# A change to a kernel

A Trainium2 kernel in raw Bass. Each change is traced through the code before it is run; then its result is given, and at the end why.

## The inputs

From the reference program:

~~~python
kernel_name = 'mk_adj_preln_d1_adj_r2_369c6d'
~~~

The reference program's inputs, by name, type and shape:

~~~text
x: float32 [64, 128, 128]
adj: float32 [64, 128, 128]
L0_gnn_w_se: float32 [3, 128]
L0_gnn_b_se: float32 [3]
L0_gnn_conv1_w: float32 [128, 128, 1]
L0_gnn_bn1_g: float32 [128]
L0_gnn_bn1_b: float32 [128]
L0_gnn_bn1_m: float32 [128]
L0_gnn_bn1_v: float32 [128]
L0_gnn_conv2_w: float32 [128, 128, 17]
L0_gnn_bn2_g: float32 [128]
L0_gnn_bn2_b: float32 [128]
L0_gnn_bn2_m: float32 [128]
L0_gnn_bn2_v: float32 [128]
L0_gnn_w_msg: float32 [128, 128]
L0_gnn_b_msg: float32 [128]
L0_gnn_w_ih: float32 [384, 256]
L0_gnn_b_ih: float32 [384]
L0_gnn_w_hh: float32 [384, 128]
L0_gnn_b_hh: float32 [384]
~~~

## The kernel

This version passes the check below. Parts that the changes do not touch are left out, as marked.

~~~python
from contextlib import ExitStack
import concourse.bass as bass
from concourse import mybir
F32 = mybir.dt.float32
F32R = mybir.dt.float32r
ALU = mybir.AluOpType
ACT = mybir.ActivationFunctionType
P = 128
NB = 64
GB = 8
NG = NB // GB
GW = GB * P
NCH = 2
# ... lines 14 to 31 left out
NBLK = NT + 10
SUBS = [
    [BB, BB + 1, BB + 2, BB + 3, W16], [BA, BA + 1, BA + 2, BA + 3, W16], [BC, BC + 1, BC + 2, BC + 3],
    [AB, AB + 1, AB + 2, AB + 3, W16], [AA, AA + 1, AA + 2, AA + 3, W16], [AC, AC + 1, AC + 2, AC + 3],
    [CB, CB + 1, CB + 2, CB + 3], [CA, CA + 1, CA + 2, CA + 3], [CC, CC + 1, CC + 2, CC + 3],
]
MW = P + 4
SLOT = 32
KD = 16
(G1, G2, B1, B2, M1, M2, V1, V2, BIR, BIZ, BIN, BHR, BHZ, BHN,
 SC1, SC2, C1B, C2B, HR, HZ, HN, HALVES) = range(22)
NPAR = 14
def gnn_kernel(nc, x_first, x_nm, x_t, adj_t, w_in, w_conv, w_gate, par_in, row_in, bias_in, ln_rows, slot_rows, out):
    ctx = ExitStack()
    with ctx:
        def sb(name, shape, dt=F32):
            return ctx.enter_context(nc.sbuf_tensor(name, shape, dt))
        def sem(name):
            return ctx.enter_context(nc.semaphore(name))
        ident = sb("ident", [P, P])
        idle = sb("idle", [P, CW], F32R)
        par = sb("par", [P, 24])
        neg_half = sb("neg_half", [P, GB])
        right_rows = sb("right_rows", [P, 2, CW], F32R)
        row_hi = right_rows[0:33, 1, 0:3 * MW]
        row = sb("row", [P, 3 * MW], F32R)
        ones = sb("ones", [P, P], F32R)
        bias = sb("bias", [P, MW])
        wt_hi = sb("wt_hi", [P, NBLK, P], F32R)
        wt_lo = sb("wt_lo", [P, NBLK, P], F32R)
        w_a = sb("w_a", [P, P + MW])
        xin = sb("xin", [P, GB, P])
        stats = sb("stats", [P, GB, 6])
        mv = sb("mv", [P, GB, 2])
        vpe = sb("vpe", [P, GB])
        rstd = sb("rstd", [P, GB])
        nmr = sb("nmr", [P, GB])
        scale = sb("scale", [P, 2, GB])
        hf = [sb(f"hf{i}", [P, GW]) for i in range(2)]
# ... lines 71 to 77 stand in the diff
        vtu = sb("vtu", [P, 2, 2, VN, GB])
        v_hi = sb("v_hi", [P, 9, VPAD, GB], F32R)
        v_lo = sb("v_lo", [P, 9, VPAD, GB], F32R)
# ... lines 81 to 86 stand in the diff
        ssq = sb("ssq", [P, GB, 3])
        sq = sb("sq", [P, GB])
        slots = sb("slots", [P, 2, GB, SLOT], F32R)
        turned = sb("turned", [P, GB, SLOT], F32R)
        rows = sb("rows", [P, 4, P], F32R)
        msg = sb("msg", [P, GB, P])
        mask = sb("mask", [P, GB, P])
        aff = sb("aff", [P, GB, P])
        n_hi = sb("n_hi", [P, P, GB], F32R)
        n_lo = sb("n_lo", [P, P, GB], F32R)
        xts = [sb(f"xt{i}", [P, GW]) for i in range(3)]
        hn = xts[2][:].rearrange("p (j c) -> p j c", c=P)
        gn = [sb(f"gn{c}", [P, CW]) for c in range(NCH)]
        gate = sb("gate", [P, 8, CW])
        gr, gz, gd, ob = ([gate[:, 2 * i + c, :] for c in range(NCH)] for i in range(4))
        early = gate[:].rearrange("p k n -> p (k n)")
        w2 = sb("w2", [P, TAPS, P])
        col_ln = w2[:, 0:2 * GB, :].rearrange("p (k j) c -> p k (j c)", k=2)
        wg = early[:, 0:9 * P].rearrange("p (k c) -> p k c", c=P)
        fb = early[:, 9 * P:17 * P].rearrange("p (k c) -> p k c", c=P)
        fbb = early[:, 17 * P:21 * P].rearrange("p (k c) -> p k c", c=P)
        fab = early[:, 21 * P:29 * P].rearrange("p (k r c) -> p k r c", r=2, c=P)
        ps = ctx.enter_context(nc.psum_tensor("ps", [P, 8, CW], F32))
        x_landed, xh_landed, xa_landed, wa_landed, w2a_landed, w2b_landed, wg_landed, par_landed, row_landed, bias_landed, mask_landed = (
            sem("x_landed"), sem("xh_landed"), sem("xa_landed"), sem("wa_landed"), sem("w2a_landed"), sem("w2b_landed"),
            sem("wg_landed"), sem("par_landed"), sem("row_landed"), sem("bias_landed"), sem("mask_landed"))
        xt_landed = [sem(f"xt_landed{i}") for i in range(3)]
        rows_stored, col_landed = sem("rows_stored"), sem("col_landed")
        out_stored = [sem(f"out_stored{c}") for c in range(NCH)]
        pair_landed = [sem(f"pair_landed{r}") for r in range(2)]
        pair_summed = [sem(f"pair_summed{r}") for r in range(2)]
        out_filled = sem("out_filled")
        out_added = [sem(f"out_added{c}") for c in range(NCH)]
        idle_set = sem("idle_set")
        pool_set, ident_ready, pool_par, par_ready, row_ready, pads_set = (
            sem("pool_set"), sem("ident_ready"), sem("pool_par"), sem("par_ready"), sem("row_ready"),
            sem("pads_set"))
        row_split, sums_ready, wt_hi_ready, wt_lo_ready = (
            sem("row_split"), sem("sums_ready"), sem("wt_hi_ready"), sem("wt_lo_ready"))
# ... lines 126 to 128 left out
        half_stats, mv_first, vpe_first, rstd_first, hn_first, h_hi_first = (
            sem("half_stats"), sem("mv_first"), sem("vpe_first"), sem("rstd_first"), sem("hn_first"), sem("h_hi_first"))
        ht_ps, hf_ready, hg_ready, h_lo_ready = (
            sem("ht_ps"), sem("hf_ready"), sem("hg_ready"), sem("h_lo_ready"))
        conv1_ps, c_ready, u_ready, vtb_ready, vtu_ready = (
            sem("conv1_ps"), sem("c_ready"), sem("u_ready"), sem("vtb_ready"), sem("vtu_ready"))
# ... lines 135 to 155 left out
        BY_TRANSPOSE = 1
# ... lines 157 to 195 left out
        def distances(engine, g):
            engine.wait_ge(s_ready, 2 * g + 2)
            if g <= BY_TRANSPOSE + 1:
                upto(engine, rows_ps, g)
            else:
                engine.wait_ge(turned_ready, g - 1 - BY_TRANSPOSE)
# ... lines 202 to 230 left out
        def _(sp):
# ... lines 232 to 250 left out
            def factor_loads(g):
                done = g - 1 - BY_TRANSPOSE
# ... lines 253 to 281 left out
            for g in range(1, NG):
                if g > BY_TRANSPOSE:
# ... lines 284 to 305 left out
        def _(pool):
# ... lines 307 to 357 left out
            pool.wait_ge(row_split, 2)
# ... lines 359 to 361 left out
            pool.tensor_tensor(row[32:33, :], row_raw[32:33, :], row_hi[32:33, :], ALU.subtract).then_inc(row_split, 1)
# ... lines 363 to 365 left out
            pool.wait_ge(row_split, 3)
# ... lines 367 to 370 left out
                if g + 1 < NG:
                    ln_scale(g + 1)
                    pool.wait_ge(scale_ready, g)
                distances(pool, g)
                pool.wait_ge(out_filled, 16 * g)
                for c in range(NCH):
                    pool.wait_ge(out_ready, NCH * (g - 1) + c + 1)
                    pool.dma_start(out[g - 1, :, cols(c)], ob[c], accum_op=ALU.add).then_inc(out_added[c], 16)
        @block.scalar
        def _(act):
            act.dma_start(par[:, 0:NPAR], par_in).then_inc(par_landed, 16)
            act.dma_start(row_raw[0:1, :], row_in).then_inc(row_landed, 16)
            act.dma_start(row_raw[32:33, :], row_in).then_inc(row_landed, 16)
            def lot_high(n):
                source, first, count = LOTS[n]
                if n == 0:
                    act.wait_ge(wa_landed, 16)
                elif n == 1:
                    act.wait_ge(w2b_landed, 16)
                elif n == 2:
                    act.wait_ge(sums_ready, 3)
                elif n == 5:
                    act.wait_ge(pair_summed[0], 16)
                elif n == 6:
                    act.wait_ge(w2a_landed, 16)
                elif n == 8:
                    act.wait_ge(pair_summed[1], 16)
                elif n == 11:
                    act.wait_ge(wg_landed, 16)
                act.activation(wt_hi[:, first:first + count, :], source, ACT.Copy).then_inc(wt_hi_ready, 1)
            def ln_rows_first(g, tiles):
                act.wait_ge(rstd_ready, g + 1)
                upto(act, ht_ps, NCH * g)
                for j in tiles:
                    last = act.activation(hn[:, j, :], xin[:, j, :], ACT.Identity, bias=nmr[:, j:j + 1],
                                          scale=rstd[:, j:j + 1])
                if j == GB - 1:
                    last.then_inc(hn_ready, NCH)
            def h_rows_first():
# ... lines 410 to 415 stand in the diff
                    act.activation(hf[0][:, cols(c)], bank(src), ACT.Relu).then_inc(hf_ready, 1)
            def by_graphs(g, c, src):
                upto(act, msg_ps, g)
                act.activation(hg[:, :, c * HALF:(c + 1) * HALF], bank(src).rearrange("p (n b) -> p b n", b=GB),
                               ACT.Relu).then_inc(hg_ready, 1)
            def h_high(g, c):
                act.wait_ge(hf_ready, NCH * g + c + 1)
                upto(act, z_ps, NCH * (g - 2) + c + 1)
                act.activation(h_hi[g % 2][:, cols(c)], hf[g % 2][:, cols(c)], ACT.Copy).then_inc(h_hi_ready, 1)
            def graphs_of(g, c):
                act.wait_ge(msg_ps, g)
                act.activation(hg[:, :, c * HALF:(c + 1) * HALF],
                               hf[g % 2][:, cols(c)].rearrange("p (n b) -> p b n", b=GB),
                               ACT.Copy).then_inc(hg_ready, 1)
            def h_rows(g, c, src):
                act.wait_ge(ht_ps, NCH * g + c + 1)
                upto(act, diff_ready, NCH * (g - 2) + c + 1)
                upto(act, z_ps, NCH * (g - 2) + c + 1)
                act.activation(h_hi[g % 2][:, cols(c)], bank(src), ACT.Relu)
                act.activation(hf[g % 2][:, cols(c)], bank(src), ACT.Relu).then_inc(hf_ready, 1)
            def conv1_rows(g, c, src):
                act.wait_ge(conv1_ps, NCH * g + c + 1)
                if c == 0:
                    upto(act, u_ready, g)
                    upto(act, v_lob_ready, 2 * g)
                act.activation(cp[:, 4 + c * HALF:4 + (c + 1) * HALF, :],
                               bank(src).rearrange("p (n b) -> p n b", b=GB), ACT.Relu,
                               bias=par[:, C1B:C1B + 1], scale=par[:, SC1:SC1 + 1]).then_inc(c_ready, 1)
            def v_high_b(g, part):
                if part == 0:
                    act.wait_ge(c_ready, NCH * g + NCH)
                    upto(act, conv2_ps, 9 * g)
                    act.activation(v_hi[:, 0, 1:1 + VN, :], cp[:, every(3, VN, 4), :],
                                   ACT.Copy).then_inc(v_hib_ready, 1)
                    return
                act.wait_ge(vtb_ready, 2 * g + 2)
                act.activation(v_hi[:, 1:3, 1:1 + VN, :], vtb[:], ACT.Copy).then_inc(v_hib_ready, 1)
            def v_high_u(g, part):
                hi = v_hi[:, 3:9].rearrange("p (u v) l b -> p u v l b", v=3)
                if part == 0:
                    act.wait_ge(u_ready, g + 1)
                    upto(act, conv2_ps, 9 * g)
                    act.activation(hi[:, :, 0, 1:1 + VN, :], u[:, :, every(1, VN), :],
                                   ACT.Copy).then_inc(v_hiu_ready, 1)
                    return
                act.wait_ge(vtu_ready, 2 * g + 2)
                for i in range(2):
                    act.activation(hi[:, i, 1:3, 1:1 + VN, :], vtu[:, i], ACT.Copy).then_inc(v_hiu_ready, 1)
# ... lines 464 to 472 left out
            def messages(g, first=0):
                act.wait_ge(msg_ps, g + 1)
                upto(act, slots_ready, g)
                both = ps[:, first:first + 3, 0:3 * MW].rearrange("p k (b d) -> p k b d", d=MW)
                act.activation(s_sb[:, 0:6, :].rearrange("p (k b) d -> p k b d", b=3), both[:, 0:2, :, P:MW],
                               ACT.Copy).then_inc(s_ready, 1)
                act.activation(s_sb[:, 6:8, :], both[:, 2, 0:2, P:MW], ACT.Copy).then_inc(s_ready, 1)
                if g == 0:
                    slots_first(0)
                upto(act, nmp_ps, NCH * g)
                act.activation(msg[:, 0:6, :].rearrange("p (k b) d -> p k b d", b=3), both[:, 0:2, :, 0:P],
                               ACT.Relu).then_inc(msg_ready, 1)
                act.activation(msg[:, 6:8, :], both[:, 2, 0:2, 0:P], ACT.Relu).then_inc(msg_ready, 1)
# ... lines 486 to 512 left out
            def exponent(g):
# ... lines 514 to 517 left out
                if g > BY_TRANSPOSE:
# ... lines 519 to 525 left out
            def n_high(g, c, src):
                act.wait_ge(nmp_ps, NCH * g + c + 1)
                upto(act, z_ps, NCH * g)
                act.activation(n_hi[:, :, 4 * c:4 * c + 4], bank(src).rearrange("p (b n) -> p n b", n=P),
# ... lines 530 to 535 left out
                act.wait_ge(ghn_ps, NCH * g + c + 1)
                upto(act, out_ready, NCH * (g - 1) + c + 1)
                act.activation(gn[c][:], bank(3), ACT.Identity, bias=par[:, HN:HN + 1],
                               scale=0.5).then_inc(ghn_ready, 1)
            def reset_rows(g, c):
                act.wait_ge(r_ps, NCH * g + c + 1)
                upto(act, rg_ready, NCH * (g - 1) + c + 1)
                act.activation(gr[c], bank(4), ACT.Tanh, bias=par[:, HR:HR + 1], scale=0.5).then_inc(r_ready, 1)
            def update_rows(g, c):
                act.wait_ge(z_ps, NCH * g + c + 1)
                upto(act, zd_ready, NCH * (g - 1) + c + 1)
                act.activation(gz[c], bank(6), ACT.Tanh, bias=par[:, HZ:HZ + 1], scale=0.5).then_inc(z_ready, 1)
            def part_ghn(p):
                act.wait_ge(ghn_ps, LAST + p)
                act.wait_ge(out_ready, LAST - 1)
                act.activation(part_of(gn, p), part_bank(p, 0), ACT.Identity, bias=par[:, HN:HN + 1],
                               scale=0.5).then_inc(ghn_ready, 1)
            def part_reset(p):
                act.wait_ge(r_ps, LAST + p)
                act.activation(part_of(gr, p), part_bank(p, 1), ACT.Tanh, bias=par[:, HR:HR + 1],
                               scale=0.5).then_inc(r_ready, 1)
            def part_update(p):
                act.wait_ge(z_ps, LAST + p)
                act.activation(part_of(gz, p), part_bank(p, 3), ACT.Tanh, bias=par[:, HZ:HZ + 1],
                               scale=0.5).then_inc(z_ready, 1)
                act.wait_ge(diff_ready, LAST - 1)
                act.wait_ge(z_ready, LAST + p)
                act.activation(hf[0][:, PART_COLS[p]], part_of(gz, p), ACT.Identity, bias=par[:, HALVES:HALVES + 1],
                               scale=-0.5).then_inc(stay_ready, 1)
            def part_candidate(p):
                act.wait_ge(v_ready, LAST + p)
                act.activation(part_of(gn, p), part_of(gn, p), ACT.Tanh,
                               bias=par[:, BIN:BIN + 1]).then_inc(cand_ready, 1)
            def candidate(g, c):
                act.wait_ge(v_ready, NCH * g + c + 1)
                act.activation(gn[c][:], gn[c][:], ACT.Tanh, bias=par[:, BIN:BIN + 1]).then_inc(cand_ready, 1)
            act.wait_ge(row_landed, 32)
            act.wait_ge(row_ready, 2)
            act.activation(row[0:1, :], row_raw[0:1, :], ACT.Copy).then_inc(row_split, 1)
            act.activation(row_hi[32:33, :], row_raw[32:33, :], ACT.Copy).then_inc(row_split, 1)
# ... lines 576 to 602 stand in the diff
            lot_high(11)
            factor_rows(0)
            lot_high(12)
            exponent(0)
            m_shared(0, 2)
            n_high(0, 0, 5)
            n_high(0, 1, 7)
            act.wait_ge(pool_par, 8)
            ghn_rows(0, 0)
            xc_high(0)
            reset_rows(0, 0)
            update_rows(0, 0)
            ln_rows_first(1, range(4, GB))
            candidate(0, 0)
            h_rows(1, 0, 0)
            h_rows(1, 1, 1)
            by_graphs(1, 0, 0)
            by_graphs(1, 1, 1)
            conv1_rows(1, 0, 2)
            conv1_rows(1, 1, 7)
            ghn_rows(0, 1)
            v_high_b(1, 0)
            v_high_b(1, 1)
            messages(1)
            v_high_u(1, 0)
            v_high_u(1, 1)
            reset_rows(0, 1)
            for g in range(1, NG):
                ahead = g + 1 < NG
                update_rows(g - 1, 1)
                if g == 1:
                    m_shared(g, 0)
                candidate(g - 1, 1)
                if g > 1:
                    m_shared(g, 0)
                if g <= BY_TRANSPOSE:
                    factor_rows(g)
                    exponent(g)
                    m_shared(g, 1)
# ... lines 642 to 657 left out
                if g > BY_TRANSPOSE:
# ... lines 659 to 665 left out
                if ahead:
                    conv1_rows(g + 1, 0, 0)
                    conv1_rows(g + 1, 1, 7 if g <= BY_TRANSPOSE else 1)
                    v_high_b(g + 1, 0)
                    v_high_b(g + 1, 1)
                if ahead:
# ... lines 672 to 675 left out
                    v_high_u(g + 1, 0)
                    v_high_u(g + 1, 1)
# ... lines 678 to 692 left out
        def _(dve):
# ... lines 694 to 733 left out
            def h_low(g, c):
# ... lines 735 to 739 left out
                dve.tensor_tensor(h_lo[g % 2][:, cols(c)], hf[g % 2][:, cols(c)], h_hi[g % 2][:, cols(c)],
                                  ALU.subtract).then_inc(h_lo_ready, 1)
# ... lines 742 to 756 left out
            def h_low_first(c, src):
                dve.wait_ge(h_hi_first, c + 1)
                dve.scalar_tensor_tensor(out=h_lo[0][:, cols(c)], in0=bank(src), scalar=0.0,
                                         in1=h_hi[0][:, cols(c)], op0=ALU.max,
                                         op1=ALU.subtract).then_inc(h_lo_ready, 1)
            def level1(g):
                dve.wait_ge(c_ready, NCH * g + NCH)
                upto(dve, v_lou_ready, 3 * g)
                n = UPAD - 1
                dve.tensor_tensor(u[:, 0, 0:n, :], cp[:, every(0, n), :], cp[:, every(1, n), :], ALU.subtract)
                dve.tensor_tensor(u[:, 1, 0:n, :], cp[:, every(2, n), :], cp[:, every(1, n), :],
                                  ALU.subtract).then_inc(u_ready, 1)
            def level2_b(g, i):
                if i == 0:
                    dve.wait_ge(c_ready, NCH * g + NCH)
                    upto(dve, v_lob_ready, 2 * g)
                dve.tensor_tensor(vtb[:, i], cp[:, every(1 + 4 * i, VN, 4), :], cp[:, every(3, VN, 4), :],
                                  ALU.subtract).then_inc(vtb_ready, 1)
            def level2_u(g):
                dve.wait_ge(u_ready, g + 1)
                odd = u[:, :, every(1, VN), :]
                dve.tensor_tensor(vtu[:, :, 0], u[:, :, every(0, VN), :], odd, ALU.subtract).then_inc(vtu_ready, 1)
                dve.tensor_tensor(vtu[:, :, 1], u[:, :, every(2, VN), :], odd, ALU.subtract).then_inc(vtu_ready, 1)
            def v_low_b(g, part):
                upto(dve, conv2_ps, 9 * g)
                dve.wait_ge(v_hib_ready, 2 * g + 1 + part)
                if part:
                    dve.tensor_tensor(v_lo[:, 1:3, 1:1 + VN, :], vtb[:], v_hi[:, 1:3, 1:1 + VN, :],
                                      ALU.subtract).then_inc(v_lob_ready, 1)
                    return
                dve.tensor_tensor(v_lo[:, 0, 1:1 + VN, :], cp[:, every(3, VN, 4), :], v_hi[:, 0, 1:1 + VN, :],
                                  ALU.subtract).then_inc(v_lob_ready, 1)
            def v_low_u(g, part):
                hi = v_hi[:, 3:9].rearrange("p (u v) l b -> p u v l b", v=3)
                lo = v_lo[:, 3:9].rearrange("p (u v) l b -> p u v l b", v=3)
                dve.wait_ge(v_hiu_ready, 3 * g + 1 + part)
                if part == 0:
                    dve.tensor_tensor(lo[:, :, 0, 1:1 + VN, :], u[:, :, every(1, VN), :], hi[:, :, 0, 1:1 + VN, :],
                                      ALU.subtract).then_inc(v_lou_ready, 1)
                else:
                    i = part - 1
                    dve.tensor_tensor(lo[:, i, 1:3, 1:1 + VN, :], vtu[:, i], hi[:, i, 1:3, 1:1 + VN, :],
                                      ALU.subtract).then_inc(v_lou_ready, 1)
            def join_b(g, t):
                if t == 0:
                    dve.wait_ge(mbs_ready, 3 * g + 1)
                    upto(dve, y_ready, 7 * (g - 1) + 1)
                dve.wait_ge(conv2_ps, 9 * g + 2 + t)
                dve.scalar_tensor_tensor(out=mb[:, :, t, :], in0=quarter(1 + t), scalar=par[:, SC2:SC2 + 1],
# ... lines 806 to 811 stand in the diff
                dve.tensor_tensor(y[:].rearrange("p (j s b) -> p j s b", s=2, b=GB),
                                  hf[g % 2][:].rearrange("p (j s b) -> p j s b", s=2, b=GB),
                                  mb[:].rearrange("p l t b -> p (l t) b").unsqueeze(2).broadcast_to(
                                      [P, HALF, 2, GB]), ALU.add).then_inc(y_ready, 1)
            def y_at(s):
                return y[:].rearrange("p (l t s b) -> p l t s b", t=2, s=2, b=GB)[:, :, :, s, :]
            def add_shared(g, s):
                dve.wait_ge(mbs_ready, 3 * g + 2 + s)
                dve.wait_ge(y_ready, 7 * g + 1)
                dve.tensor_tensor(y_at(s), y_at(s),
                                  mbs[1 + s][:].rearrange("p (l b) -> p l b", b=GB).unsqueeze(2).broadcast_to(
                                      [P, QUART, 2, GB]), ALU.add).then_inc(y_ready, 1)
            def join_y(g, s, t):
                dve.wait_ge(conv2_ps, 9 * g + 3 * (1 + s) + 2 + t)
                dve.wait_ge(y_ready, 7 * g + 2 + 3 * s)
                at = y_at(s)[:, :, t, :]
                dve.scalar_tensor_tensor(out=at, in0=quarter(1 + t), scalar=par[:, SC2:SC2 + 1], in1=at,
                                         op0=ALU.mult, op1=ALU.add).then_inc(y_ready, 1)
            def xc_low(g, c):
                dve.wait_ge(xc_hi_ready, NCH * g + c + 1)
                upto(dve, z_ps, NCH * (g - 1) + c + 1)
                dve.scalar_tensor_tensor(out=xc_lo[:, cols(c)], in0=y[:, cols(c)], scalar=0.0, in1=xc_hi[:, cols(c)],
                                         op0=ALU.max, op1=ALU.subtract).then_inc(xc_lo_ready, 1)
            def raw_messages(g):
                dve.wait_ge(msg_ps, g + 1)
                dve.wait_ge(bias_landed, 16)
                dve.wait_ge(slots_ready, g)
                both = ps[:, 0:3, 0:3 * MW].rearrange("p k (b d) -> p k b d", d=MW)
                to = s_sb[:, 0:6, :].rearrange("p (k b) d -> p k b d", b=3)
                dve.tensor_tensor(to, both[:, 0:2, :, P:MW],
                                  bias[:, P:MW].unsqueeze(1).unsqueeze(1).broadcast_to([P, 2, 3, MW - P]),
                                  ALU.add).then_inc(s_ready, 1)
                dve.tensor_tensor(s_sb[:, 6:8, :], both[:, 2, 0:2, P:MW],
                                  bias[:, P:MW].unsqueeze(1).broadcast_to([P, 2, MW - P]), ALU.add).then_inc(s_ready, 1)
                dve.wait_ge(nmp_ps, NCH * g)
                to = msg[:, 0:6, :].rearrange("p (k b) d -> p k b d", b=3)
                dve.tensor_tensor(to, both[:, 0:2, :, 0:P],
                                  bias[:, 0:P].unsqueeze(1).unsqueeze(1).broadcast_to([P, 2, 3, P]),
                                  ALU.add).then_inc(raw_ready, 1)
                dve.tensor_tensor(msg[:, 6:8, :], both[:, 2, 0:2, 0:P],
# ... lines 852 to 857 left out
            def n_low(g, c, src):
# ... lines 859 to 861 left out
                dve.tensor_tensor(n_lo[:, :, bs], bank(src).rearrange("p (b n) -> p n b", n=P), n_hi[:, :, bs],
# ... lines 863 to 871 left out
            def turn(g):
                done = g - 1 - BY_TRANSPOSE
# ... lines 874 to 939 left out
            dve.memset(idle[:].bitcast(F32), 0.0).then_inc(idle_set, 1)
            dve.memset(cp[:, 0:4, :], 0.0).then_inc(pads_set, 1)
            dve.memset(cp[:, 4 + P:CPAD, :], 0.0).then_inc(pads_set, 1)
            for v in (v_hi, v_lo):
                dve.memset(v[:, :, 0:1, :].bitcast(F32), 0.0).then_inc(pads_set, 1)
                dve.memset(v[:, :, 1 + VN:VPAD, :].bitcast(F32), 0.0).then_inc(pads_set, 1)
            dve.wait_ge(xh_landed, 16)
            for j in range(4):
                last = stats_of(0, j)
            last.then_inc(half_stats, 1)
            dve.wait_ge(half_stats, 1)
            some_moments(slice(0, 4))
            ln_first(0, slice(0, 4))
            dve.wait_ge(x_landed, 16)
            for j in range(4, GB):
                last = stats_of(0, j)
            last.then_inc(stats_ready, 1)
            dve.wait_ge(stats_ready, 1)
            some_moments(slice(4, GB))
            ln_first(1, slice(4, GB))
            dve.wait_ge(rstd_first, 1)
            hn_rows_first(slice(0, 4))
            dve.wait_ge(rstd_first, 2)
            offset(slice(6, GB))
            hn_rows_first(slice(4, 6))
            lot_low(0)
            dve.wait_ge(w2a_landed, 16)
            dve.tensor_tensor(fb[:, 0:4, :], w2[:, 0:8:2, :], w2[:, 1:8:2, :], ALU.add).then_inc(sums_ready, 1)
            h_low_first(0, 6)
            h_low_first(1, 7)
            dve.wait_ge(w2b_landed, 16)
            dve.tensor_tensor(fb[:, 4:8, :], w2[:, 8:16:2, :], w2[:, 9:16:2, :], ALU.add).then_inc(sums_ready, 1)
            dve.wait_ge(sums_ready, 2)
            dve.tensor_tensor(fbb, fb[:, 0:8:2, :], fb[:, 1:8:2, :], ALU.add).then_inc(sums_ready, 1)
            dve.wait_ge(pads_set, 6)
            dve.wait_ge(c_ready, NCH)
            dve.tensor_copy(v_hi[:, 0, 1:1 + VN, :], cp[:, every(3, VN, 4), :]).then_inc(v_hib_ready, 1)
            lot_low(1)
            v_low_b(0, 0)
# ... lines 979 to 995 stand in the diff
            slots_low_first(1)
            lot_low(8)
            add_h(0)
            add_shared(0, 0)
            join_y(0, 0, 0)
            lot_low(9)
            join_y(0, 0, 1)
            lot_low(10)
            masked(0, 0)
            masked(0, 1)
            lot_low(11)
            add_shared(0, 1)
            lot_low(12)
            ln_stats(1, range(0, 4))
            n_low(0, 0, 5)
            n_low(0, 1, 7)
            join_y(0, 1, 0)
            join_y(0, 1, 1)
            ln_stats(1, range(4, GB))
            dve.wait_ge(stats_ready, 2)
            dve.wait_ge(hn_ready, NCH)
            some_moments(slice(0, GB))
            ln_first(2, slice(0, GB))
            xc_low(0, 0)
            xc_low(0, 1)
            ln_stats(2, range(0, 4))
            dve.wait_ge(rstd_first, 3)
            offset(slice(4, GB))
            dve.wait_ge(ht_ps, NCH)
            hn_rows_first(slice(0, 4))
            reset(0, 0)
            ln_stats(2, range(4, GB))
            change(0, 0)
            h_low(1, 0)
            h_low(1, 1)
            put_out(0, 0)
            moments(2)
            level2_b(1, 0)
            level2_b(1, 1)
            level1(1)
            v_low_b(1, 0)
            v_low_b(1, 1)
            level2_u(1)
            for part in range(3):
                v_low_u(1, part)
            reset(0, 1)
            for g in range(1, NG):
# ... lines 1043 to 1054 left out
                if g <= BY_TRANSPOSE:
# ... lines 1056 to 1066 left out
                if g <= BY_TRANSPOSE:
# ... lines 1068 to 1070 left out
                if g <= BY_TRANSPOSE:
# ... lines 1072 to 1091 left out
                if g > BY_TRANSPOSE:
# ... lines 1093 to 1096 left out
                if ahead:
                    level2_b(g + 1, 0)
                    level2_b(g + 1, 1)
                    level1(g + 1)
                    v_low_b(g + 1, 0)
                    v_low_b(g + 1, 1)
                if ahead:
                    reset(g, 0)
                    level2_u(g + 1)
                    update(g, 0)
                    raw_messages(g + 1)
                    for part in range(3):
                        v_low_u(g + 1, part)
# ... lines 1110 to 1129 left out
        def _(pe):
# ... lines 1131 to 1136 left out
                    pe.wait_ge(hn_first, c + 1)
                    if c:
                        pe.wait_ge(hn_ready, NCH)
                elif g == 1 and c == 0:
                    pe.wait_ge(hn_first, 3)
                else:
                    pe.wait_ge(hn_ready, NCH * g + c + 1)
                if g == 1:
                    if c == 0:
                        pe.wait_ge(mbs_ready, 3)
                    else:
                        pe.wait_ge(y_ready, 6)
                for j in range(4):
                    last = pe.transpose(ps[:, dst, j * P:(j + 1) * P], hn[:, 4 * c + j, :], ident[:])
                last.then_inc(ht_ps, 1)
            def conv1(g, c, dst):
                pe.wait_ge(h_lo_ready, NCH * g + c + 1)
                if c == 0:
                    if g == 1:
                        pe.wait_ge(y_ready, 7)
                    else:
                        upto(pe, mbs_ready, 3 * g)
                elif dst == 1:
                    pe.wait_ge(y_ready, 7 * g)
                else:
                    upto(pe, n_lo_ready, NCH * g)
                three(bank(dst), CONV1, h_hi[g % 2][:, cols(c)], h_lo[g % 2][:, cols(c)], True,
                      True).then_inc(conv1_ps, 1)
            def conv1_first(c, dst):
                h, low = h_hi[0][:, cols(c)], h_lo[0][:, cols(c)]
                pe.wait_ge(h_hi_first, c + 1)
                pe.wait_ge(wt_hi_ready, 1)
                pe.matmul(bank(dst), wt_hi[:, CONV1, :], h, start=True, stop=False)
                pe.wait_ge(wt_lo_ready, 1)
                pe.matmul(bank(dst), wt_lo[:, CONV1, :], h, start=False, stop=False)
                pe.wait_ge(h_lo_ready, c + 1)
                pe.matmul(bank(dst), wt_hi[:, CONV1, :], low, start=False, stop=True).then_inc(conv1_ps, 1)
            COUNTS = (3, 3, 2)
            def message_biases(first):
                for k, count in enumerate(COUNTS):
                    pe.matmul(ps[:, first + k, 0:count * MW], ones[:], row[:, 0:count * MW], start=True, stop=False)
            def messages(g, first=0):
                pe.wait_ge(c_ready, NCH * g + (NCH if g > BY_TRANSPOSE + 1 else 1))
                pe.wait_ge(hg_ready, NCH * g + NCH)
                upto(pe, y_ready, 7 * g)
                biased = g <= BY_MATMUL
                if g and biased:
                    message_biases(first)
                for k, count in enumerate(COUNTS):
                    for i in range(count):
                        last = pe.matmul(ps[:, first + k, i * MW:(i + 1) * MW], hg[:, 3 * k + i, :], w_a[:, P:P + MW],
                                         start=not biased, stop=not biased or i == count - 1)
                last.then_inc(msg_ps, 1)
            def factor_transposes(g):
                pe.wait_ge(slots_ready, g + 1)
                pe.wait_ge(c_ready, NCH * g + NCH)
                for k in range(4):
                    side, q = k % 2, k // 2
                    src = slots[:, side, 4 * q:4 * q + 4, :].rearrange("p b s -> p (b s)").bitcast(F32)
                    last = pe.transpose(ps[:, 7, k * P:(k + 1) * P], src, ident[:])
                last.then_inc(rows_ps, 1)
            def distance(g):
                if g > BY_TRANSPOSE:
                    pe.wait_ge(rows_landed, 80 * (g - BY_TRANSPOSE))
                    pe.wait_ge(v_ready, NCH * g)
                    pe.wait_ge(n_lo_ready, NCH * g)
                    for q in range(2):
                        last = pe.matmul(bank(5 + 2 * q), rows[:, 2 * q, :], right_rows[:, q, :], start=True, stop=True)
                    last.then_inc(dist_ps, 1)
                    return
                pe.wait_ge(rows_ready, g + 1)
                if g == 0:
                    pe.wait_ge(msg_ready, 2)
                upto(pe, v_ready, NCH * g)
                upto(pe, z_ready, NCH * g)
                for q in range(2):
                    for i in range(4):
                        rs = slice(SLOT * i, SLOT * i + KD)
                        last = pe.matmul(ps[:, 3 + i, q * P:(q + 1) * P], rows[rs, 2 * q, :], rows[rs, 2 * q + 1, :],
                                         start=True, stop=True)
                last.then_inc(dist_ps, 1)
            def gather(g, c, dst):
                pe.wait_ge(a_ready, NCH * g + c + 1)
                if c == 0:
                    pe.wait_ge(msg_ready, 2 * g + 2)
# ... lines 1222 to 1225 left out
            def sub_conv_first(q):
# ... lines 1227 to 1230 left out
                if i == 0:
                    pe.wait_ge(v_hib_ready, 1 + min(v, 1))
                    if v == 0:
                        pe.wait_ge(c_ready, 1)
# ... lines 1235 to 1280 left out
            def gates_h(g, c, ahead):
                h = (h_hi[g % 2][:, cols(c)], h_lo[g % 2][:, cols(c)])
                if c == 0 and g > BY_TRANSPOSE:
# ... lines 1284 to 1299 left out
            def n_last(g, c):
                return c == 0 and g > BY_TRANSPOSE
# ... lines 1302 to 1351 left out
                h = (h_hi[1][:, PART_COLS[p]], h_lo[1][:, PART_COLS[p]])
                if p == 1:
                    pe.wait_ge(ghn_ready, LAST)
                else:
                    pe.wait_ge(mbs_ready, 3 * NG)
                    pe.wait_ge(y_ready, 7 * NG)
                    pe.wait_ge(n_lo_ready, NCH * NG)
                three(part_bank(p, 0), HH(N), *h, True, True).then_inc(ghn_ps, 1)
            def part_inputs(p):
                first = HALF + (p - 1) * QUART
                nm = [n[:, first:first + QUART, :] for n in (n_hi, n_lo)]
                xc = (xc_hi[:, PART_COLS[p]], xc_lo[:, PART_COLS[p]])
                return nm, xc
            def part_gate(p, gate_no, dst, done):
                h = (h_hi[1][:, PART_COLS[p]], h_lo[1][:, PART_COLS[p]])
                nm, xc = part_inputs(p)
                if p == 1:
                    pe.wait_ge(z_ready if gate_no == Z else r_ready, LAST)
                three(part_bank(p, dst), HH(gate_no), *h, True, False)
                three(part_bank(p, dst), IH(gate_no, 1), *nm, False, False)
                pe.wait_ge(xc_lo_ready, NCH * NG)
                three(part_bank(p, dst), IH(gate_no, 0), *xc, False, True).then_inc(done, 1)
            def part_n(p):
                nm, xc = part_inputs(p)
                if p == 1:
                    pe.wait_ge(v_ready, LAST)
                three(part_bank(p, 2), IH(N, 1), *nm, True, False)
                three(part_bank(p, 2), IH(N, 0), *xc, False, True).then_inc(gin_ps, 1)
            def keep_busy(count):
                for _ in range(count):
                    pe.matmul(bank(1), idle[:, 0:P], idle[:], start=True, stop=True)
            pe.wait_ge(idle_set, 1)
            keep_busy(16)
            pe.wait_ge(ident_ready, 1)
            h_transpose(0, 0, 6)
            keep_busy(1)
            h_transpose(0, 1, 7)
            conv1_first(0, 0)
            conv1_first(1, 2)
# ... lines 1391 to 1401 stand in the diff
            factor_transposes(0)
            sub_conv_first(6)
            distance(0)
            sub_conv_first(7)
            sub_conv_first(8)
            gather(0, 0, 5)
            gather(0, 1, 7)
            gates_h(0, 0, True)
            gates_n(0, 0)
            gates_xc_first()
            gates_h(0, 1, True)
            h_transpose(1, 0, 0)
            h_transpose(1, 1, 1)
            gates_n(0, 1)
            conv1(1, 0, 2)
            conv1(1, 1, 7)
            xc_reset(0, 1)
            messages(1)
            xc_rest(0, 1)
            for g in range(1, NG):
                ahead = g + 1 < NG
                sub_conv(g, 0)
                sub_conv(g, 1)
                sub_conv(g, 2)
                if g <= BY_TRANSPOSE:
                    factor_transposes(g)
                sub_conv(g, 3)
                if g <= BY_TRANSPOSE:
                    distance(g)
                sub_conv(g, 4)
                sub_conv(g, 5)
                if g <= BY_TRANSPOSE:
                    gather(g, 0, 5)
                sub_conv(g, 6)
                if g <= BY_TRANSPOSE:
                    gather(g, 1, 7)
                sub_conv(g, 7)
                if g > BY_TRANSPOSE:
                    distance(g)
                sub_conv(g, 8)
                gates_h(g, 0, ahead)
                if g > BY_TRANSPOSE:
                    gather(g, 0, 5)
                    gather(g, 1, 7)
                if ahead:
                    conv1(g + 1, 0, 0)
                    conv1(g + 1, 1, 7 if g <= BY_TRANSPOSE else 1)
                if g <= BY_TRANSPOSE:
# ... lines 1450 to 1454 left out
                if ahead:
                    gates_h(g, 1, ahead)
                    messages(g + 1)
# ... lines 1458 to 1471 left out
def kernel(**inputs):
# ... lines 1473 to 1496 left out
    arrays["bias_in"] = np.broadcast_to(one, (P, MW))
# ... lines 1498 to 1507 left out
~~~

## The check

Each version is built for the chip and then run in the instruction-level simulator with its race detector on. The run must end, and the outputs must be finite and agree with the reference within bounds. A version can fail by a data race, a semaphore race, a deadlock, NaN or inf, wrong values, a read of memory that it has not written, or a refusal by the build. The simulator fills memory that was never written with NaN and refuses most reads of bytes that still belong to an earlier tile. The race detector takes semaphore waits and drains, with what follows from them, as order. Queue order serves between TensorE's matmuls and transposes, except in the row-tile case below; on another engine it does not order a compute instruction's write after an earlier compute instruction's read, whatever the distance. It also counts as data races, when nothing orders them, two engines on one PSUM bank and 32-partition quadrant, reads included; two matmuls from different row tiles of one tiling mode into one bank and quadrant; and two Pool instructions in which different Q7 cores both read or both write the same 16 partitions, the cores being counted from each operand's start partition. A wait on an engine's compute instruction covers its earlier compute instructions. Most reads of SBUF or PSUM bytes last written under another tensor's name are refused, padding included.

## Change 1, to the kernel above

~~~diff
--- before.py
+++ after.py
@@ -71,7 +71,6 @@
         h_hi = [sb(f"h_hi{i}", [P, GW], F32R) for i in range(2)]
         h_lo = [sb(f"h_lo{i}", [P, GW], F32R) for i in range(2)]
         hg = sb("hg", [P, GB, P])
-        row_raw = hg[0:33].rearrange("p b n -> p (b n)")[:, 0:3 * MW]
         cp = sb("cp", [P, CPAD, GB])
         u = sb("u", [P, 2, UPAD, GB])
         vtb = sb("vtb", [P, 2, VN, GB])
@@ -81,6 +80,7 @@
         mbs = [sb(f"mbs{i}", [P, QW]) for i in range(3)]
         mb = sb("mb", [P, QUART, 2, GB])
         y = sb("y", [P, GW])
+        row_raw = y[0:33, 0:3 * MW]
         xc_hi = sb("xc_hi", [P, GW], F32R)
         xc_lo = sb("xc_lo", [P, GW], F32R)
         s_sb = sb("s_sb", [P, GB, 4])
@@ -410,6 +410,7 @@
                 for c, src in ((0, 6), (1, 7)):
                     act.wait_ge(ht_ps, c + 1)
                     act.activation(h_hi[0][:, cols(c)], bank(src), ACT.Relu).then_inc(h_hi_first, 1)
+                    by_graphs(0, c, src)
             def hf_rows_first():
                 for c, src in ((0, 6), (1, 7)):
                     act.wait_ge(h_lo_ready, c + 1)
@@ -576,27 +577,25 @@
             lot_high(0)
             ln_rows_first(0, (6, 7))
             h_rows_first()
-            lot_high(1)
             act.wait_ge(pool_par, 5)
             act.wait_ge(pads_set, 2)
             conv1_rows(0, 0, 0)
             conv1_rows(0, 1, 2)
+            lot_high(1)
             lot_high(2)
             act.wait_ge(pads_set, 6)
-            hf_rows_first()
             lot_high(3)
             v_high_b(0, 1)
+            messages(0, 3)
             lot_high(4)
-            act.wait_ge(row_split, 3)
-            by_graphs(0, 0, 6)
-            by_graphs(0, 1, 7)
+            hf_rows_first()
             lot_high(5)
             v_high_u(0, 0)
             m_shared(0, 0)
-            for n in range(6, 11):
+            lot_high(6)
+            v_high_u(0, 1)
+            for n in range(7, 11):
                 lot_high(n)
-            v_high_u(0, 1)
-            messages(0, 3)
             slots_first(1)
             m_shared(0, 1)
             slots_first(2)
@@ -806,6 +805,8 @@
                                          in1=mbs[0][:].rearrange("p (l b) -> p l b", b=GB), op0=ALU.mult,
                                          op1=ALU.add).then_inc(mb_ready, 1)
             def add_h(g):
+                if g == 0:
+                    dve.wait_ge(row_split, 3)
                 dve.wait_ge(mb_ready, 2 * g + 2)
                 upto(dve, xc_lo_ready, NCH * g)
                 upto(dve, xc_hi_ready, NCH * g)
@@ -979,17 +980,17 @@
             level2_b(0, 0)
             level2_b(0, 1)
             lot_low(2)
+            v_low_b(0, 1)
             lot_low(3)
-            v_low_b(0, 1)
+            level1(0)
             lot_low(4)
-            level1(0)
+            v_low_u(0, 0)
+            level2_u(0)
             lot_low(5)
-            v_low_u(0, 0)
             join_b(0, 0)
+            v_low_u(0, 1)
             lot_low(6)
-            level2_u(0)
             lot_low(7)
-            v_low_u(0, 1)
             join_b(0, 1)
             slots_low_first(0)
             v_low_u(0, 2)
@@ -1391,11 +1392,10 @@
             pe.wait_ge(row_split, 3)
             pe.wait_ge(row_ready, 4)
             message_biases(3)
-            keep_busy(2)
+            messages(0, 3)
             sub_conv_first(0)
             sub_conv_first(1)
             sub_conv_first(2)
-            messages(0, 3)
             sub_conv_first(3)
             sub_conv_first(4)
             sub_conv_first(5)
~~~

### Trace

1. The diff, hunk by hunk.
- Hunks 1 and 2: `row_raw` moves from `hg[0:33]` to `y[0:33, 0:3 * MW]`.
- Hunk 3: `by_graphs(0, c, src)` joins `h_rows_first`; it reads banks 6 and 7, writes `hg`, raises `hg_ready`.
- Hunk 4 (ScalarE): `lot_high(1)` goes behind `conv1_rows`; `messages(0, 3)` comes earlier (banks 3 to 5, `s_sb`, `msg`); `hf_rows_first` later; the `row_split` wait and the old `by_graphs` calls go; `v_high_u(0, 1)` follows `lot_high(6)`.
- Hunk 5: `add_h(0)` waits on `row_split` 3.
- Hunk 6 (VectorE): `v_low_b(0, 1)`, `level1(0)`, `v_low_u`, `level2_u(0)` are reordered among the `lot_low` calls.
- Hunk 7 (TensorE): `keep_busy(2)` goes; `messages(0, 3)` precedes `sub_conv_first(0)`.

2. `row_raw` in `y`. The view is 33 partitions by 396 fp32 columns inside 1024; no space is added. Two DMAs write partitions 0 and 32 under the name `y`. ScalarE reads both behind `row_landed` 32 and raises `row_split` to 2. GpSimd reads partition 32 behind `row_split` 2 and raises it to 3. Can `y` be overwritten first? Its first printed writer is `add_h(0)`, now behind `dve.wait_ge(row_split, 3)`, the full count. The later readers of `y` follow `y_ready`.

3. The removed `act.wait_ge(row_split, 3)` guarded `hg` against the readers of `row_raw`. That alias is gone, so the wait has nothing left to guard there.

4. `by_graphs` in its new place. With g = 0 its only wait is `upto(act, msg_ps, 0)`. ScalarE's order becomes:
- wait `ht_ps` 1; Relu of bank 6 into `h_hi[0]`, `h_hi_first` = 1; read of bank 6 into `hg`, `hg_ready` = 1;
- wait `ht_ps` 2; Relu of bank 7, `h_hi_first` = 2; read of bank 7 into `hg`, `hg_ready` = 2.
The banks are filled, since `ht_ps` covers the transposes. Who else touches them at that time?

5. VectorE's `h_low_first(0, 6)` has one wait, `dve.wait_ge(h_hi_first, c + 1)`, and reads `in0=bank(src)` on all partitions. `h_hi_first` = 1 comes from the Relu, which precedes the new read of bank 6. So that wait does not cover `by_graphs(0, 0, 6)`.

6. Does an earlier VectorE wait cover it? Ahead stand `rstd_first`, `lot_low(0)` and `w2a_landed`. The body of `lot_low` is left out. Its partner `lot_high(0)` and `ln_rows_first(0, (6, 7))` precede `h_rows_first` on ScalarE, and `lot_high(1)` now follows `conv1_rows(0, 0, 0)`, which needs `h_lo_ready` 1 through `conv1_first`. A wait on `lot_high(1)` or later would be a cycle, so no lot count there can cover the read.

7. The opposite order fails too: ScalarE sees `h_lo_ready` only through `conv1_ps` in `conv1_rows`, after `by_graphs`. In the passing order both `by_graphs` calls came after `hf_rows_first`, with its `act.wait_ge(h_lo_ready, c + 1)`. That cover is lost.

8. Bank 7 repeats the pattern: `h_low_first(1, 7)` waits for `h_hi_first` 2, and `by_graphs(0, 1, 7)` is the next ScalarE instruction. The Trainium skill, "PSUM — Partial Sum Buffer", states that two engines on one bank and quadrant collide even when both only read, and the check counts it. ScalarE and VectorE reads of banks 6 and 7 are unordered on every schedule: a data race.

9. TensorE `messages(0, 3)` waits for `c_ready` 1 and `hg_ready` 2, both raised by ScalarE before anything that depends on `msg_ps`. Banks 3 to 5 still get `message_biases(3)` first, in queue order. ScalarE `messages(0, 3)` waits for `msg_ps` 1, which TensorE raises without needing lots 1 to 4. The body of `slots_first(0)` is left out.

10. VectorE reorder. `v_low_b(0, 1)` needs `v_hib_ready` 2 from `v_high_b(0, 1)`, which needs `vtb_ready` 2 from the earlier `level2_b` calls. `v_low_u(0, 0)` needs `v_high_u(0, 0)`, behind `lot_high(5)` and `u_ready` 1; `level1(0)` precedes it. `v_low_u(0, 1)` needs `v_high_u(0, 1)`, behind `m_shared(0, 0)`, `lot_high(6)` and `vtu_ready` 2; `level2_u(0)` precedes it. The printed waits form no cycle. `m_shared` and `sub_conv_first` are largely left out.

11. `hf_rows_first` now reads banks 6 and 7 later. `factor_transposes(0)` overwrites bank 7 behind `slots_ready` 1; its source lines are left out, but the slot steps follow `hf_rows_first` on ScalarE. This lies later than step 8 in any case. The removed `keep_busy(2)` carried no wait or increment.

12. Weighing. The alias move is closed by the `row_split` 3 wait. A cycle through unseen lines is only possible and would come later. The bank 6 conflict between `by_graphs(0, 0, 6)` and `h_low_first(0, 6)` is certain and met early, so the run should stop on a data race.

Verdict before the run: it fails with a data race (chance of passing: 4 in 100).

### Result

The version failed with a data race.

~~~text
PsumBankConflict: PSUM bank conflict (core 0): DVE READ(ps) and the earlier Activation READ(ps) both use PSUM bank 6, partitions 0-31, and nothing orders them: the earlier instruction is Activation instruction #10 and engine DVE is only synchronized with Activation instructions through #9.
Prior Instruction I-504 : ACT Activation out=[dt.float32@hg_set:[[1024, 128], [128, 8], [1, 64]]] in=[dt.float32@ps_set+3072:[[4096, 128], [1, 8], [8, 64]], 0, 1, 0] func=ActivationFunctionType.Relu  update:S[hg_ready]++1
Current Instruction I-1181 : DVE TensorScalarPtr wait:S[h_hi_first]>=1 out=[dt.float32r@h_lo0_set:[[1024, 128], [1, 512]]] in=[dt.float32@ps_set+3072:[[4096, 128], [1, 512]], 0, dt.float32r@h_hi0_set:[[1024, 128], [1, 512]]] op0=AluOpType.max reverse0=False op1=AluOpType.subtract reverse1=False apply_transpose=False is_tensor_scalar_addr=False is_scalar_tensor_tensor=True is_tensor_tensor_scan=False negate_second_output=False  update:S[h_lo_ready]++1
~~~

## Trying a fix

Steps 5 to 8 found this fault. The ScalarE instruction #10 of the message is `by_graphs(0, 0, 6)`. The VectorE instruction is `h_low_first(0, 6)`, whose wait on `h_hi_first` 1 covers ScalarE only through #9. The VectorE read has to follow `hg_ready` `c + 1`, for bank 7 too.

~~~diff
--- before.py
+++ after.py
@@ -756,4 +756,5 @@
             def h_low_first(c, src):
                 dve.wait_ge(h_hi_first, c + 1)
+                dve.wait_ge(hg_ready, c + 1)
                 dve.scalar_tensor_tensor(out=h_lo[0][:, cols(c)], in0=bank(src), scalar=0.0,
                                          in1=h_hi[0][:, cols(c)], op0=ALU.max,
~~~

Each `by_graphs` raises `hg_ready` without needing `h_low_first`, so the wait adds no cycle. It orders both ScalarE reads of a bank before the VectorE read, and `hf_rows_first` still waits for `h_lo_ready`. All printed increments of `hg_ready` come from ScalarE. The remaining risk is a fault that this stop hid, in the left-out bodies of `slots_first`, `sub_conv_first` or `m_shared`, now that `messages(0, 3)` comes earlier. Passing is the likelier outcome. Chance of passing: 78 in 100.

The patched version passed the check.

The run confirms that the bank 6 conflict is gone and that no further fault shows in the simulator; the patched version was not run on a chip. The patch cures the fault, since VectorE's read of each bank in `h_low_first` now follows both ScalarE reads of it in `h_rows_first`, and the third ScalarE read, in `hf_rows_first`, still waits for `h_lo_ready`. Every moved line of the change stays. It gives up any overlap of `h_low_first` with the same bank's `by_graphs`. The wait on `h_hi_first` in `h_low_first` is now redundant.

## Why change 1 failed

The deciding rule is the check's, and the Trainium skill, "PSUM — Partial Sum Buffer", states it too: two engines on one bank and quadrant collide even when both only read. In the original kernel both `by_graphs` calls followed `hf_rows_first`, whose `act.wait_ge(h_lo_ready, c + 1)` ordered them after VectorE's reads.

A chip could give wrong values if the two reads overlap in time: by that page, overlapping ScalarE and VectorE reads raise `PSUM_COLLISION` and mostly return wrong data (not run).

The trace in hindsight. The forecast of a data race was right. Step 5 decided it; steps 6 and 7 closed both directions of order. Step 11 is false in one point: the slot steps do not all follow `hf_rows_first` on ScalarE, since `slots_first(0)` runs inside `messages(0, 3)`, which the change puts ahead of `hf_rows_first`; `slots_first(1)` and `slots_first(2)` do follow it. The verdict did not rest on this. Step 7 says too much with "only": `hf_rows_first` also waits on `h_lo_ready` directly, but it too comes after `by_graphs`, so the missing order stands. Step 6 rested partly on the left-out `lot_low`, and the message bears it out. Steps 9 to 11 also rested partly on left-out bodies (`slots_first`, `m_shared`, `sub_conv_first`, the slot steps). The patched version keeps the `row_raw` alias in `y`, the early `by_graphs`, the VectorE reorder and the later `hf_rows_first`, so in the simulator the cycle doubt of step 10 and the bank 7 doubt of step 11 did not materialise there.

To carry over. When a PSUM access is moved on one engine, list every other engine's access to that bank and quadrant, reads included, and check that waits or drains, directly or through other engines, order the pair: a wait on a compute instruction's increment covers that instruction and its engine's earlier compute instructions, not the instruction issued after it. Look also for the wait that stood before the access in its old place.
